# A change to a kernel

A Trainium2 kernel in raw Bass. Each change is traced through the code before it is run; then its result is given, and at the end why.

## The inputs

The reference program's inputs, by name, type and shape:

~~~text
x: float32 [32, 64, 256]
ctx_2048: float32 [32, 64, 256]
L0_attn_w_q: float32 [256, 2048]
L0_attn_b_q: float32 [2048]
L0_attn_w_k: float32 [256, 2048]
L0_attn_b_k: float32 [2048]
L0_attn_w_v: float32 [256, 2048]
L0_attn_b_v: float32 [2048]
L0_attn_w_o: float32 [2048, 256]
L0_attn_b_o: float32 [256]
L0_xattn_w: float32 [256]
L0_xattn_u: float32 [256]
L0_ffn_gate_w: float32 [16, 256]
L0_ffn_expert_up_w: float32 [16, 352, 256]
L0_ffn_expert_down_w: float32 [16, 256, 176]
L0_ffn_shared_up_w: float32 [704, 256]
L0_ffn_shared_down_w: float32 [256, 352]
L1_attn_Wq: float32 [256, 256]
L1_attn_Wk: float32 [256, 256]
L1_attn_Wv: float32 [256, 256]
L1_attn_Wout: float32 [256, 256]
L1_attn_lambda_q1: float32 [8]
L1_attn_lambda_k1: float32 [8]
L1_attn_lambda_q2: float32 [8]
L1_attn_lambda_k2: float32 [8]
L1_attn_rms_weight: float32 [16]
L1_xattn_decay: float32 []
L1_xattn_W_in: float32 [256, 256]
L1_xattn_b_in: float32 [256]
L1_xattn_W_out: float32 [256, 256]
L1_xattn_b_out: float32 [256]
L1_xattn_gamma: float32 [256]
L1_xattn_beta: float32 [256]
L1_ffn_weight: float32 [256, 256]
L1_ffn_rram_variation: float32 [256, 256]
~~~

## The kernel

This version passes the check below. Parts that the changes do not touch are left out, as marked.

~~~python
import numpy as np
import concourse.bass as bass
from concourse import mybir
from contextlib import ExitStack
BATCH, SEQ, DIM = 32, 64, 256
P = 128
KC = DIM // P
TOK = 256
NBLK = BATCH * SEQ // TOK
TC = TOK // P
BB = TOK // SEQ
NEG = -1e38
H0, D0 = 16, 128
GH = 4
# ... lines 15 to 49 left out
def attention_and_wkv(nc, x, ctx_ch, w_qkv, w_o, b_qkv, b_o, wkv_wu, ident_h, mask_h, x_mid):
# ... lines 51 to 55 left out
    with ExitStack() as st:
# ... lines 57 to 85 left out
        qk = sb("qk", [P, 2, GH, 2, TOK])
# ... lines 87 to 268 left out
        def _(pe):
# ... lines 270 to 300 left out
            def scores(n, par):
# ... lines 302 to 306 left out
                for c in range(TC):
                    for hh in range(GH):
                        for s in range(2):
                            t0 = c * P + s * SEQ
                            mm = nc.tensor.matmul(
                                p_score[SEQ * s:SEQ * s + SEQ, c * GH + hh, :],
                                qk[:, par, hh, 0, t0:t0 + SEQ], qk[:, par, hh, 1, t0:t0 + SEQ],
# ... lines 314 to 422 left out
        def _(act):
# ... lines 424 to 433 left out
            def copy_qk(n, g, hh, par):
# ... lines 435 to 438 left out
                for o in range(2):
                    ins = nc.scalar.activation(qk[:, par, hh, o, :],
# ... lines 441 to 732 left out
def experts_and_layer1(nc, x_mid, summary, w_up, w_down, gate, sel_h, w_qk, w_v, w_wo, lambdas,
# ... lines 734 to 739 left out
    with ExitStack() as st:
# ... lines 741 to 760 left out
        circ = sb("circ", [P, P])
# ... lines 762 to 768 left out
        xin = sb("xin", [P, TC, DIM])
        xres = sb("xres", [P, TC, DIM])
        xnm = sb("xnm", [P, TC, DIM])
        xtn = sb("xtn", [P, KC, TOK])
        xt_hi = sb("xt_hi", [P, KC, TOK], f32r)
        xt_lo = sb("xt_lo", [P, KC, TOK], f32r)
        silu = sb("silu", [P, 2, TOK])
        act_w = sb("act_w", [P, 2, 2, TOK])
        lg_t = sb("lg_t", [NEXP, TOK])
        lg = sb("lg", [P, TC, NEXP])
        r2 = sb("r2", [P, 5, TC])
        gpad = sb("gpad", [P, TC, 16])
        grep = sb("grep", [P, TC, 16])
        gtop = sb("gtop", [P, TC, 8])
        gsel = sb("gsel", [P, TC, 8])
        gmask = sb("gmask", [P, TC, 4])
        epad = sb("epad", [P, TC, 24])
        erep = sb("erep", [P, TC, 24])
        etop = sb("etop", [P, TC, 8])
        esel = sb("esel", [P, TC, 8])
        cw = sb("cw", [P, TC, NEXP])
        cw16 = sb("cw16", [P, TC, 3, 32], bf16)
        cw_t = sb("cw_t", [96, TOK], bf16)
        nstat = sb("nstat", [P, 5, TC, 6])
        nmv = sb("nmv", [P, 5, TC, 2])
        nrs = sb("nrs", [P, 5, TC])
        x3 = sb("x3", [P, TC, DIM])
        att = sb("att", [P, TC, DIM])
        xt1 = sb("xt1", [P, KC, TOK])
        bc = sb("bc", [P, TC, DIM])
        rope = sb("rope", [P, 2, TOK])
        q_bd = sb("q_bd", [P, 4, TC, P])
        UW = USUB * SEQ
        work = sb("work", [P, 5 * UW])
        k_bd = work[:, 0:2 * UW].rearrange("p (n a b) -> p n a b", n=2, b=SEQ)
        ex = work[:, 2 * UW:4 * UW].rearrange("p (n a b) -> p n a b", n=2, b=SEQ)
        k_st = work[:, 4 * UW:].rearrange("p (m c b) -> p m c b", m=4, b=SEQ)
        TW = 2 * KC * P
        stage = [work[:, n * 2 * TW:(n + 1) * 2 * TW] for n in range(2)]
        rmx = sb("rmx", [P, 2, USUB])
        rsm = sb("rsm", [P, USUB])
        rin = sb("rin", [P, 2, USUB])
        dif = sb("dif", [P, 2, USUB // 2 * SEQ])
        wt = sb("wt", [P, 2, 2, P])
        v_bd = sb("v_bd", [P, TC, 2, H1 // 2, 32])
        ss = sb("ss", [P, 2 * H1])
        ssr = sb("ssr", [P, 2 * H1])
        keep = sb("keep", [P, 2 * H1])
        xq = sb("xq", [P, TC, DIM], bf16)
        xq_t = sb("xq_t", [P, KC, TOK], bf16)
        xq_a = ex[:, 0, :, :].rearrange("p a b -> p (a b)")
        xq_b = ex[:, 1, :, :].rearrange("p a b -> p (a b)")
        sq = rope[:, :, :].rearrange("p a b -> p (a b)")
        att_t = rope
        x4 = wt[:, :, :, :].rearrange("p a b c -> p a (b c)")
        zn = dif
        p_g = pb("p_g", [P, 2, TOK])
        p_u = pb("p_u", [P, 2, TOK])
        p_c = pb("p_c", [P, 2, TOK])
        p_acc = pb("p_acc", [P, TC, DIM])
        p_s = [pb(f"p_s{n}", [P, 2 * TOK]) for n in range(2)]
        p_m = pb("p_m", [P, 2 * TOK])
        p_o = pb("p_o", [P, TC, DIM])
        names = """d_early f_done f_read f_chain g_read d_const d_w0 d_w1 d_x d_res d_bc d_out s_set set_chain const16 w_hi_done w_lo_done
            pre_done pre_read g_done u_done c_done tanh_done t_done a_done down_done x3_ready
            m_chain l_chain lnv0 lnv1 lnv2 lnv3 lnv4 lnr0 lnr1 lnr2 lnr3 lnr4 xn_ready xt_hi_done
            xt_split exg_done cw_ready n1_ready l_done l_read s_done s_read qk_ready
            kbd_ready inv1_ready scaled dif_ready pv_done o_read abs_done ss_ready
            ssr_ready att_ready xq_ready exp1_done""".split()
        S = {n: sem(n) for n in names}
        LAST = NBLK - 1
        NCONST = 13
        X_T, LG, LG_T, CW_T = range(4)
        NPRE = 4
        T1, VAL, CD, AT_T = 0, 1, 2, 2 + NUNIT
        NL = 3 + NUNIT
        XQ_T, FFN = range(2)
        NF = 2
        WOUT = 4 + NUNIT
        NS = 5 + NUNIT
# ... lines 849 to 867 stand in the diff
            for a in SCHED[p]:
                if a[0] in ("qk", "score", "wout"):
                    SPOS[a] = len(SPOS)
        assert SPOS[("wout",)] == WOUT
        def sequence(i, parts, moe, stage_of, pre_of, end):
            for p in range(NPAIR):
                if "experts" in parts:
                    moe(i, p)
                for what, *args in SCHED[p]:
                    if what.startswith("pre_"):
                        if "prepare" in parts and what in pre_of:
                            pre_of[what](i + 1, *args)
                    elif what.startswith("f_"):
                        if "finish" in parts and what in stage_of:
                            stage_of[what](i - 2, *args)
                    elif "attend" in parts and what in stage_of:
                        stage_of[what](i - 1, *args)
            if "experts" in parts:
                end(i)
        FIRST, SECOND = {"experts", "prepare"}, {"experts", "prepare", "attend"}
        FULL = {"experts", "prepare", "attend", "finish"}
        FINAL = {"experts", "attend", "finish"}
        DRAIN = [{"attend", "finish"}, {"finish"}]
        PRE = [a for p in range(NPAIR) for a in SCHED[p] if a[0].startswith("pre_")]
        UT = [(u // 4, u // 2 % 2, u % 2) for u in range(NUNIT)]
        block = st.enter_context(nc.Block())
        @block.sync
        def _(sp):
            def weights(p):
                w = slice(2 * p, min(2 * p + 2, FT))
                n = (w.stop - w.start) * TW
                wait(sp, S["w_lo_done"], p - 1)
                sp.dma_start(stage[p % 2][:, 0:n], w_up[:, 2 * p * TW:2 * p * TW + n]
                             ).then_inc(S[f"d_w{p % 2}"], 16)
                sp.dma_start(down[:, w, :], w_down[:, w, :]).then_inc(S[f"d_w{p % 2}"], 16)
            sp.dma_start(xin[:, :, :], mid_blk[0]).then_inc(S["d_x"], 16)
            sp.dma_start(ident[:, :], ident_h).then_inc(S["d_early"], 16)
            sp.dma_start(gate_w[:, :, :], gate).then_inc(S["d_early"], 16)
            weights(0)
            sp.dma_start(sel[:, :, :], sel_h).then_inc(S["d_early"], 16)
            weights(1)
            sp.wait_ge(S["xn_ready"], 1)
            sp.dma_start(xin[:, :, :], mid_blk[1]).then_inc(S["d_x"], 16)
            sp.dma_start(xres[:, :, :], mid_blk[0]).then_inc(S["d_res"], 16)
            for p in range(2, NPAIR):
                weights(p)
            for dst, src in ((rope_t, rope_h), (bd_mask, bd_mask_h), (circ, circ_h), (mask16, mask_h),
                             (qk_w, w_qk), (v_w, w_v), (wo_w, w_wo), (rms_c, rms_col)):
                sp.dma_start(dst.ap(), src).then_inc(S["d_const"], 16)
            sp.dma_start(gamma_r[:, :], gamma.partition_broadcast(P)).then_inc(S["d_const"], 16)
            sp.dma_start(beta_r[:, :], beta.partition_broadcast(P)).then_inc(S["d_const"], 16)
            sp.dma_start(lam[:, :, :].rearrange("p a b -> p (a b)"),
                         lambdas.partition_broadcast(P)).then_inc(S["d_const"], 16)
            sp.dma_start(att[:, :, :], w_ffn[:, 0]).then_inc(S["d_const"], 16)
            sp.dma_start(xt1[:, :, :], w_ffn[:, 1]).then_inc(S["d_const"], 16)
            def residual(i):
                sp.wait_ge(S["x3_ready"], i)
                sp.dma_start(xres[:, :, :], mid_blk[i]).then_inc(S["d_res"], 16)
            def store(b):
                sp.wait_ge(S["f_read"], NF * (b + 1))
                sp.dma_start(out_blk[b], bc[:, :, :]).then_inc(S["d_out"], 16)
            def load(i):
                sp.wait_ge(S["xn_ready"], i)
                sp.dma_start(xin[:, :, :], mid_blk[i]).then_inc(S["d_x"], 16)
            def summary_load(b):
                wait(sp, S["d_out"], 16 * b)
                for s in range(2):
                    sp.dma_start(bc[SEQ * s:SEQ * s + SEQ, :, :],
                                 sum_blk[b][s].partition_broadcast(SEQ)).then_inc(S["d_bc"], 16)
            residual(1)
            load(2)
            summary_load(0)
            with sp.Fori(2, LAST) as i:
                residual(i)
                store(i - 2)
                load(i + 1)
                summary_load(i - 1)
            residual(LAST)
            for i in range(LAST, NBLK + 2):
                store(i - 2)
                if i <= NBLK:
                    summary_load(i - 1)
            sp.wait_ge(S["d_out"], 16 * NBLK)
        @block.gpsimd
        def _(pool):
            pool.memset(half[:, :], -0.5).then_inc(S["s_set"], 1)
            pool.memset(q_bd[:, :, :, :], 0.0).then_inc(S["s_set"], 1)
            pool.memset(v_bd[:, :, :, :, :], 0.0).then_inc(S["s_set"], 1)
            pool.memset(cw16[:, :, :, :], 0.0).then_inc(S["s_set"], 1)
            pool.memset(gpad[:, :, :], -1.0).then_inc(S["s_set"], 1)
            pool.memset(gsel[:, :, :], -1.0).then_inc(S["s_set"], 1)
            pool.memset(epad[:, :, :], -1.0).then_inc(S["s_set"], 1)
            pool.memset(esel[:, :, :], -1.0).then_inc(S["s_set"], 1)
            pool.wait_ge(S["s_set"], 8)
            pool.memset(cw16[:, :, 0, NEXP:NEXP + 1], 1.0).then_inc(S["s_set"], 1)
            def power(n, b):
                pool.wait_ge(S[f"lnv{n}"], b + 1)
                pool.tensor_tensor(nrs[:, n, :], nmv[:, n, :, 1], half[:, 0:TC], ALU.pow
                                   ).then_inc(S[f"lnr{n}"], 1)
            def spread_keys(b, u):
                m, hf, c = UT[u]
                if u % 4 == 0:
                    pool.wait_ge(S["qk_ready"], 4 * b + (2 if m == 0 else 4))
                    if u == 0:
                        wait(pool, S["d_const"], 16 * NCONST)
                if u >= 2:
                    pool.wait_ge(S["s_done"], NS * b + SPOS[("score", u - 2)] + 1)
                else:
                    wait(pool, S["s_done"], NS * b)
                pool.tensor_tensor(
                    k_bd[:, u % 2, :, :],
                    k_st[:, 2 * m + hf, c, :].unsqueeze(1).broadcast_to([P, USUB, SEQ]),
                    bd_mask[:, :].unsqueeze(2).broadcast_to([P, USUB, SEQ]), ALU.mult
                ).then_inc(S["kbd_ready"], 1)
            def scale(b, u):
                pool.wait_ge(S["inv1_ready"], NUNIT * b + u + 1)
                if u >= 2:
                    pool.wait_ge(S["l_done"], NL * b + CD + u - 1)
                else:
                    wait(pool, S["l_done"], NL * b)
                    wait(pool, S["xq_ready"], b)
                pool.tensor_tensor(ex[:, u % 2, :, :], ex[:, u % 2, :, :],
                                   rin[:, u % 2, :].unsqueeze(2).broadcast_to([P, USUB, SEQ]),
                                   ALU.mult).then_inc(S["scaled"], 1)
                pool.wait_ge(S["scaled"], NUNIT * b + u + 1)
                pool.tensor_tensor(dif[:, u % 2, :].rearrange("p (a b) -> p a b", b=SEQ),
                                   ex[:, u % 2, 0:USUB:2, :], ex[:, u % 2, 1:USUB:2, :], ALU.add
                                   ).then_inc(S["dif_ready"], 1)
            def rms(b):
                pool.wait_ge(S["ss_ready"], b + 1)
                pool.tensor_tensor(ssr[:, :], ss[:, :], half[:, :], ALU.pow).then_inc(S["ssr_ready"], 1)
            def sum_stage(b, u):
                scale(b, u)
            def moe(i, p):
                pass
            stages = {"norm1": lambda b: power(1, b), "keys": spread_keys, "sum": sum_stage,
                      "rms": rms, "f_norm_z": lambda b: power(2, b), "f_norm_y": lambda b: power(3, b),
                      "f_norm_x": lambda b: power(4, b)}
            pres = {"pre_norm": lambda b: power(0, b)}
            def end(i):
                pass
            power(0, 0)
            sequence(0, FIRST, moe, stages, pres, end)
            sequence(1, SECOND, moe, stages, pres, end)
            with pool.Fori(2, LAST) as i:
                sequence(i, FULL, moe, stages, pres, end)
            sequence(LAST, FINAL, moe, stages, pres, end)
            for n in range(2):
                sequence(NBLK + n, DRAIN[n], moe, stages, pres, end)
        @block.tensor
        def _(pe):
            tenant = {"last": None}
            def split3(out, l_hi, l_lo, r_hi, r_lo, start, stop):
                nc.tensor.matmul(out, l_hi, r_hi, start=start, stop=False, skip_group_check=True)
                nc.tensor.matmul(out, l_hi, r_lo, start=False, stop=False, skip_group_check=True)
                return nc.tensor.matmul(out, l_lo, r_hi, start=False, stop=stop, skip_group_check=True)
            def bank_free():
                if tenant["last"] is not None:
                    pe.wait_ge(*tenant["last"])
# ... lines 1027 to 1060 left out
            def pre_cw(b):
# ... lines 1062 to 1115 left out
            def qk(b, n):
                m, which = n // 2, n % 2
                pe.wait_ge(S["l_read"], NL * b + T1 + 1)
                bank = s_bank(b, SPOS[("qk", n)])
# ... lines 1120 to 1125 left out
            def val(b):
# ... lines 1127 to 1132 left out
            def score(b, u):
                m, hf, c = UT[u]
                pe.wait_ge(S["kbd_ready"], NUNIT * b + u + 1)
                bank = s_bank(b, SPOS[("score", u)])
# ... lines 1137 to 1141 left out
            def circ_stage(b, u):
                pe.wait_ge(S["dif_ready"], NUNIT * b + u + 1)
                bank_free()
                for q in range(2):
                    mm = nc.tensor.matmul(p_m[:, q * P:q * P + P], dif[:, u % 2, q * P:q * P + P],
                                          circ[:, :], start=True, stop=True)
# ... lines 1148 to 1164 left out
            def wout(b):
# ... lines 1166 to 1192 left out
            stages = {"t1": t1, "qk": qk, "val": val, "score": score, "circ": circ_stage, "pv": pv,
                      "at": attn_t, "wout": wout, "f_xqt": xq_transpose, "f_ffn": ffn}
            pres = {"pre_xt": pre_xt, "pre_gate": pre_gate, "pre_soft": pre_soft, "pre_cw": pre_cw}
            pe.wait_ge(S["d_early"], 16 * 3)
            for what, in PRE:
                if what == "pre_cw":
# ... lines 1199 to 1212 left out
        def _(act):
# ... lines 1214 to 1225 left out
            def pre_cw(b):
# ... lines 1227 to 1245 left out
            def val(b):
# ... lines 1247 to 1255 left out
            def exp1(b, u):
                act.wait_ge(S["s_read"], NS * b + SPOS[("score", u)] + 1)
# ... lines 1258 to 1275 left out
            stages = {"t1": t1, "val": val, "score": exp1, "circ": circ_copy, "rms": rms, "at": at_copy}
            pres = {"pre_xt": pre_xt, "pre_gate": pre_gate, "pre_soft": pre_soft, "pre_cw": pre_cw}
# ... lines 1278 to 1306 left out
        def _(dve):
# ... lines 1308 to 1324 left out
            chains = {}
            def pre_norm(b):
# ... lines 1327 to 1329 left out
                chains["m"] = Chain(dve, S["m_chain"], b, M_STEPS)
                norm(chains["m"], 0, b, xin, xnm, "xn_ready")
            def pre_soft(b):
                ch = chains["m"]
# ... lines 1334 to 1339 left out
            def pre_top(b):
                ch = chains["m"]
# ... lines 1342 to 1384 left out
            def pre_cw(b):
# ... lines 1386 to 1396 left out
                dve.wait_ge(S["u_done"], n + 1)
                dve.wait_ge(S["g_read"], n + 1)
                wait(dve, S["down_done"], NPAIR * i + max(p - 1, 0))
                a = act_w[:, p % 2, 0:w, :]
                nc.vector.tensor_tensor(a, p_u[:, 0:w, :], silu[:, 0:w, :], ALU.mult
                                        ).then_inc(S["t_done"], 1)
                dve.wait_ge(S["c_done"], n + 1)
                dve.wait_ge(S["t_done"], n + 1)
                nc.vector.tensor_tensor(a, p_c[:, 0:w, :], a, ALU.mult).then_inc(S["a_done"], 1)
            def end(i):
                dve.wait_ge(S["down_done"], NPAIR * (i + 1))
                dve.wait_ge(S["d_res"], 16 * (i + 1))
                wait(dve, S["s_read"], NS * i)
                nc.vector.tensor_tensor(x3[:, :, :], p_acc[:, :, :], xres[:, :, :], ALU.add
                                        ).then_inc(S["x3_ready"], 1)
            def norm1(b):
                dve.wait_ge(S["x3_ready"], b + 1)
                wait(dve, S["n1_ready"], b)
                wait(dve, S["l_done"], NL * b)
                chains["l"] = Chain(dve, S["l_chain"], b, L_STEPS)
                norm(chains["l"], 1, b, x3, att, "n1_ready")
            def qk(b, n):
                ch = chains["l"]
                m, which = n // 2, n % 2
                dve.wait_ge(S["s_done"], NS * b + SPOS[("qk", n)] + 1)
                if n == 0:
                    wait(dve, S["s_done"], NS * b)
                else:
                    dve.wait_ge(S["qk_ready"], 4 * b + n)
                dst = rope[:, :, :].rearrange("p o (b t) -> p o b t", t=SEQ)
                bank = p_s[SPOS[("qk", n)] % 2][:, :].rearrange("p (o b t) -> p o b t", o=2, t=SEQ)
                for o in range(2):
                    ins = nc.vector.tensor_tensor(
                        dst[:, o], bank[:, o],
                        rope_t[:, o, :].unsqueeze(1).broadcast_to([P, BB, SEQ]), ALU.mult)
                    if o == 0:
                        ch.also(ins)
                ins.then_inc(S["s_read"], 1)
                dve.wait_ge(S["s_read"], NS * b + SPOS[("qk", n)] + 1)
                if which:
                    wait(dve, S["kbd_ready"], NUNIT * b)
                for hf in range(2):
                    for s in range(2):
                        rows, to = slice(SEQ * hf, SEQ * hf + SEQ), slice(SEQ * s, SEQ * s + SEQ)
                        src = rope[:, :, :].rearrange("p o (c s t) -> p o c s t", c=TC, s=2)
                        o_ap = (k_st[to, 2 * m + hf, :, :] if which
                                else q_bd[to, 2 * m + hf, :, SEQ * s:SEQ * s + SEQ])
                        ins = nc.vector.tensor_tensor(o_ap, src[rows, 0, :, s, :],
                                                      src[rows, 1, :, s, :], ALU.add)
                        if not (hf and s):
                            ch.also(ins)
                ins.then_inc(S["qk_ready"], 1)
            def score(b, u):
                ch = chains["l"]
                dve.wait_ge(S["s_done"], NS * b + SPOS[("score", u)] + 1)
                if u < 2:
                    wait(dve, S["xq_ready"], b)
                wait(dve, S["dif_ready"], NUNIT * b + max(u - 1, 0))
                bank = p_s[SPOS[("score", u)] % 2][:, :].rearrange("p (a b) -> p a b", b=SEQ)
                ch(nc.vector.tensor_reduce(rmx[:, u % 2, :], bank, AX.X, ALU.max))
                nc.vector.tensor_tensor(ex[:, u % 2, :, :], bank,
                                        rmx[:, u % 2, :].unsqueeze(2).broadcast_to([P, USUB, SEQ]),
                                        ALU.subtract).then_inc(S["s_read"], 1)
            def sums(b, u):
                ch = chains["l"]
                dve.wait_ge(S["exp1_done"], NUNIT * b + u + 1)
                wait(dve, S["scaled"], NUNIT * b + max(u - 1, 0))
                ch(nc.vector.tensor_reduce(rsm[:, :], ex[:, u % 2, :, :], AX.X, ALU.add))
                ch(nc.vector.reciprocal(rin[:, u % 2, :], rsm[:, :]))
                nc.vector.tensor_scalar(rin[:, u % 2, 1:USUB:2], rin[:, u % 2, 1:USUB:2],
                                        neg_lam[:, 0:1], None, ALU.mult).then_inc(S["inv1_ready"], 1)
            def rms(b):
                ch = chains["l"]
                dve.wait_ge(S["abs_done"], b + 1)
                ch(nc.vector.tensor_scalar(sq, sq, SUM_LIMIT ** 0.5, None, ALU.min))
                ch(nc.vector.tensor_tensor(sq, sq, sq, ALU.mult))
                ch(nc.vector.tensor_reduce(ss[:, :], sq.rearrange("p (h e) -> p h e", e=16),
                                           AX.X, ALU.add))
                ch.also(nc.vector.tensor_scalar(keep[:, :], ss[:, :], SUM_LIMIT, None, ALU.is_lt))
                ch(nc.vector.tensor_scalar(ss[:, :], ss[:, :], SUM_LIMIT, RMS_SCALE ** -2 / 16,
# ... lines 1477 to 1482 stand in the diff
                a3 = att[:, :, :].rearrange("p c (h e) -> p (c h) e", e=16)
                nc.vector.tensor_tensor(a3, a3, ssr[:, :].unsqueeze(2).broadcast_to([P, 2 * H1, 16]),
                                        ALU.mult).then_inc(S["att_ready"], 1)
            def wout(b):
                dve.wait_ge(S["s_done"], NS * b + WOUT + 1)
                nc.vector.tensor_tensor(x4, x3[:, :, :],
                                        p_s[WOUT % 2][:, :].rearrange("p (c d) -> p c d", c=TC),
                                        ALU.add).then_inc(S["s_read"], 1)
                chains["l"].end()
            def norm_z(b):
                chains["f"] = ch = Chain(dve, S["f_chain"], b, F_STEPS)
                dve.wait_ge(S["s_read"], NS * b + WOUT + 1)
                norm(ch, 2, b, x4, zn, None)
                dve.wait_ge(S["d_bc"], 32 * (b + 1))
                ch(nc.vector.tensor_tensor(zn[:, :, :], zn[:, :, :], bc[:, :, :], ALU.add))
            def norm_y(b):
                ch = chains["f"]
                norm(ch, 3, b, zn, zn, None)
                ch(nc.vector.tensor_tensor(zn[:, :, :], zn[:, :, :],
                                           gamma_r[:, :].unsqueeze(1).broadcast_to([P, TC, DIM]), ALU.mult))
                ch(nc.vector.tensor_tensor(zn[:, :, :], zn[:, :, :],
                                           beta_r[:, :].unsqueeze(1).broadcast_to([P, TC, DIM]), ALU.add))
                ch(nc.vector.tensor_tensor(x4, x4, zn[:, :, :], ALU.add))
            def norm_x(b):
                ch = chains["f"]
                norm(ch, 4, b, x4, zn, None)
                flat = zn[:, :, :].rearrange("p a b -> p (a b)")
                ch.also(nc.vector.tensor_scalar(xq_a, flat, TH_X, SC_X, ALU.is_gt, ALU.mult))
                ch(nc.vector.tensor_scalar(xq_b, flat, -TH_X, SC_X, ALU.is_lt, ALU.mult))
                nc.vector.tensor_tensor(xq[:, :, :].rearrange("p a b -> p (a b)"), xq_a, xq_b,
                                        ALU.subtract).then_inc(S["xq_ready"], 1)
                ch.end()
            def xq_copy(b):
                dve.wait_ge(S["f_done"], NF * b + XQ_T + 1)
                nc.vector.tensor_copy(xq_t[:, :, :].rearrange("p a b -> p (a b)"),
                                      p_m[:, :].bitcast(bf16)[:, 0:KC * TOK]
                                      ).then_inc(S["f_read"], 1)
            def ffn(b):
                dve.wait_ge(S["f_done"], NF * b + FFN + 1)
# ... lines 1522 to 1528 stand in the diff
                dve.wait_ge(S["d_const"], 16 * NCONST)
                ch = Chain(dve, S["set_chain"], 0, 0)
                ch(nc.vector.tensor_tensor(lam[:, 0:2, :], lam[:, 0:2, :], lam[:, 2:4, :], ALU.mult))
                ch(nc.vector.tensor_reduce(lam_s[:, 0:2], lam[:, 0:2, :], AX.X, ALU.add))
                dve.wait_ge(S["const16"], 2)
                ch(nc.vector.tensor_tensor(neg_lam[:, :], lam_s[:, 3:4], lam_s[:, 2:3], ALU.subtract))
                ch(nc.vector.tensor_scalar(neg_lam[:, :], neg_lam[:, :], -LAMBDA_INIT, None, ALU.add))
                ch(nc.vector.tensor_scalar(wo_w[:, :, :], wo_w[:, :, :], rms_c[:, 0:1], 1.0 - LAMBDA_INIT,
                                           ALU.mult, ALU.mult))
                w, r = att[:, :, :], dif[:, :, :]
                ch.also(nc.vector.tensor_scalar(r, w, TH_W, SC_W, ALU.is_gt, ALU.mult))
                ch(nc.vector.tensor_scalar(w, w, -TH_W, SC_W, ALU.is_lt, ALU.mult))
                ch(nc.vector.tensor_tensor(r, r, w, ALU.subtract))
                ch(nc.vector.tensor_tensor(r, r, xt1[:, :, :], ALU.add))
                for n in range(3):
                    ch(nc.vector.tensor_copy(ffn_w[:, n, :, :], r))
                    if n < 2:
                        ch(nc.vector.tensor_tensor(r, r, ffn_w[:, n, :, :], ALU.subtract))
            def weights_lo(p):
                dve.wait_ge(S["w_hi_done"], p + 1)
                w = slice(2 * p, min(2 * p + 2, FT))
                nc.vector.tensor_tensor(up_lo[:, w].rearrange("p a b c d -> p (a b c d)"),
                                        stage[p % 2][:, 0:(w.stop - w.start) * TW],
                                        up_hi[:, w].rearrange("p a b c d -> p (a b c d)").bitcast(f32),
                                        ALU.subtract).then_inc(S["w_lo_done"], 1)
            def moe_first(i, p):
                moe(i, p)
                if p + 2 < NPAIR:
                    weights_lo(p + 2)
            dve.wait_ge(S["s_set"], 9)
            for what, in PRE:
                if what in pres:
                    pres[what](0)
                if what in ("pre_soft", "pre_top"):
                    weights_lo(0 if what == "pre_soft" else 1)
            sequence(0, FIRST, moe_first, stages, pres, end)
            constants()
            sequence(1, SECOND, moe, stages, pres, end)
            with dve.Fori(2, LAST) as i:
                sequence(i, FULL, moe, stages, pres, end)
            sequence(LAST, FINAL, moe, stages, pres, end)
            for n in range(2):
                sequence(NBLK + n, DRAIN[n], moe, stages, pres, end)
def summaries(nc, ctx_tok, decay, reverse, seq_of, w_in, b_in, w_out, b_out, ident_h, summary):
    f32 = mybir.dt.float32
    ALU, ACT, AX = mybir.AluOpType, mybir.ActivationFunctionType, mybir.AxisListType
    NTILE = BATCH * SEQ // P
    with ExitStack() as st:
        def sb(name, shape, dt=f32):
            return st.enter_context(nc.sbuf_tensor("c_" + name, shape, dt))
        def sem(name):
            return st.enter_context(nc.semaphore("c_" + name))
        ctx = sb("ctx", [P, NTILE, DIM])
        lhs = sb("lhs", [P, NTILE, BATCH])
        rev = sb("rev", [P, SEQ])
        ident = sb("ident", [P, P])
        win = sb("win", [P, KC, DIM])
        wout = sb("wout", [P, KC, DIM])
        bias_in = sb("bias_in", [BATCH, DIM])
        bias_out = sb("bias_out", [BATCH, DIM])
        dk = sb("dk", [P, 2])
        kk = sb("kk", [P, SEQ])
        one = sb("one", [P, SEQ])
        g = sb("g", [P, SEQ])
        coeff = sb("coeff", [P, 1])
        total = sb("total", [P, 1])
        rows = sb("rows", [BATCH, DIM])
        cols = sb("cols", [P, KC, BATCH])
        p_sum = st.enter_context(nc.psum_tensor("c_p_sum", [BATCH, 2 * DIM], f32))
        p_t = st.enter_context(nc.psum_tensor("c_p_t", [P, 4 * P], f32))
        d_small, d_ctx, d_bias, d_sum = sem("d_small"), sem("d_ctx"), sem("d_bias"), sem("d_sum")
        ones_set, exp_done, chain = sem("ones_set"), sem("exp_done"), sem("chain")
        weighed, sum_done, rows_ready = sem("weighed"), sem("sum_done"), sem("rows_ready")
        t_done, cols_ready = sem("t_done"), sem("cols_ready")
        block = st.enter_context(nc.Block())
        @block.sync
        def _(sp):
            sp.dma_start(dk[:, 0:1], decay.partition_broadcast(P)).then_inc(d_small, 16)
            sp.dma_start(rev[:, :], reverse).then_inc(d_small, 16)
            sp.dma_start(lhs[:, :, :], seq_of).then_inc(d_small, 16)
# ... lines 1609 to 1611 left out
            sp.dma_start(wout[:, :, :], w_out).then_inc(d_bias, 16)
# ... lines 1613 to 1651 left out
        def _(pe):
# ... lines 1653 to 1659 left out
            for n in range(2):
# ... lines 1661 to 1667 left out
                for k in range(KC):
                    mm = nc.tensor.matmul(p_sum[:, half * DIM:half * DIM + DIM], cols[:, k, :],
                                          (win, wout)[n][:, k, :], start=k == 0, stop=k == KC - 1)
                mm.then_inc(sum_done, 1)
C_INS = ["ctx_tok", "decay", "reverse", "seq_of", "w_in", "b_in", "w_out", "b_out", "ident"]
B_INS = ["w_up", "w_down", "gate", "sel", "w_qk", "w_v", "w_wo", "lambdas", "rms_col", "gamma",
         "beta", "w_ffn", "rope", "bd_mask", "circ", "ident", "mask1"]
A_INS = ["x", "ctx_ch", "w_qkv", "w_o", "b_qkv", "b_o", "wkv_wu", "ident", "mask"]
def lay_out(inputs):
# ... lines 1677 to 1717 left out
    qk = [f["L1_attn_Wq"], f["L1_attn_Wq"][:, swap], f["L1_attn_Wk"], f["L1_attn_Wk"][:, swap]]
    put("w_qk", np.stack([rows(a) for a in qk], axis=1))
# ... lines 1720 to 1736 left out
    circ = (filt * np.cos(2 * np.pi * k * d[:, :, None] / SEQ)).sum(-1) / SEQ
    put("circ", np.kron(np.eye(2), circ).astype(np.float32))
# ... lines 1739 to 1764 left out
~~~

## The check

Each version is built for the chip and then run in the instruction-level simulator with its race detector on. The run must end, and the outputs must be finite and agree with the reference within bounds. A version can fail by a data race, a semaphore race, a deadlock, NaN or inf, wrong values, a read of memory that it has not written, or a refusal by the build. The simulator fills memory that was never written with NaN and refuses most reads of bytes that still belong to an earlier tile. The race detector takes semaphore waits and drains, with what follows from them, as order. Queue order serves between TensorE's matmuls and transposes, except in the row-tile case below; on another engine it does not order a compute instruction's write after an earlier compute instruction's read, whatever the distance. It also counts as data races, when nothing orders them, two engines on one PSUM bank and 32-partition quadrant, reads included; two matmuls from different row tiles of one tiling mode into one bank and quadrant; and two Pool instructions in which different Q7 cores both read or both write the same 16 partitions, the cores being counted from each operand's start partition. A wait on an engine's compute instruction covers its earlier compute instructions. Most reads of SBUF or PSUM bytes last written under another tensor's name are refused, padding included.

## Change 1, to the kernel above

~~~diff
--- before.py
+++ after.py
@@ -849,19 +849,19 @@
         SCHED = {
             0: [("norm1",), ("f_norm_z",)],
             1: [("t1",), ("f_norm_y",)],
-            2: [("f_norm_x",), ("qk", 0), ("qk", 1), ("val",), ("keys", 0), ("keys", 1)],
-            3: [("f_xqt",), ("score", 0), ("score", 1), ("qk", 2), ("qk", 3), ("keys", 2), ("keys", 3)],
-            4: [("f_ffn",), ("sum", 0), ("sum", 1), ("score", 2), ("score", 3), ("keys", 4), ("keys", 5)],
+            2: [("qk", 0), ("qk", 1), ("val",), ("keys", 0), ("keys", 1), ("f_norm_x",)],
+            3: [("qk", 2), ("qk", 3), ("score", 0), ("score", 1), ("keys", 2), ("keys", 3)],
+            4: [("f_xqt",), ("sum", 0), ("sum", 1), ("score", 2), ("score", 3), ("keys", 4), ("keys", 5)],
             5: [("pre_norm",), ("sum", 2), ("sum", 3), ("circ", 0), ("circ", 1),
-                ("score", 4), ("score", 5), ("keys", 6), ("keys", 7)],
+                ("score", 4), ("score", 5), ("keys", 6), ("keys", 7), ("f_ffn",)],
             6: [("pre_xt",), ("sum", 4), ("sum", 5), ("pv", 0), ("pv", 1), ("circ", 2), ("circ", 3),
                 ("score", 6), ("score", 7)],
             7: [("pre_gate",), ("sum", 6), ("sum", 7), ("pv", 2), ("pv", 3), ("circ", 4), ("circ", 5)],
             8: [("pre_soft",), ("pv", 4), ("pv", 5), ("circ", 6), ("circ", 7)],
             9: [("pre_top",), ("pv", 6), ("pv", 7)],
             10: [("rms",)],
-            11: [("at",)],
-            12: [("pre_cw",), ("wout",)],
+            11: [("rms_end",)],
+            12: [("pre_cw",), ("at",), ("wout",)],
         }
         SPOS = {}
         for p in range(NPAIR):
@@ -1477,6 +1477,8 @@
                                            ALU.min, ALU.mult))
                 nc.vector.tensor_scalar(ss[:, :], ss[:, :], 1e-5, None, ALU.add
                                         ).then_inc(S["ss_ready"], 1)
+            def rms_end(b):
+                ch = chains["l"]
                 dve.wait_ge(S["ssr_ready"], b + 1)
                 ch(nc.vector.tensor_tensor(ssr[:, :], ssr[:, :], keep[:, :], ALU.mult))
                 dve.wait_ge(S["o_read"], b + 1)
@@ -1522,7 +1524,7 @@
                 nc.vector.tensor_tensor(bc[:, :, :], p_m[:, :].rearrange("p (c d) -> p c d", c=TC),
                                         x4, ALU.add).then_inc(S["f_read"], 1)
             stages = {"norm1": norm1, "qk": qk, "score": score, "sum": sums, "rms": rms,
-                      "wout": wout, "f_norm_z": norm_z, "f_norm_y": norm_y, "f_norm_x": norm_x,
+                      "rms_end": rms_end, "wout": wout, "f_norm_z": norm_z, "f_norm_y": norm_y, "f_norm_x": norm_x,
                       "f_xqt": xq_copy, "f_ffn": ffn}
             pres = {"pre_norm": pre_norm, "pre_soft": pre_soft, "pre_top": pre_top, "pre_cw": pre_cw}
             def constants():
~~~

### Trace

1. Hunks in order.
 - SCHED: `f_norm_x` moves behind `keys 1` in p2. `qk 2/3` move ahead of `score 0/1` in p3. `f_xqt` goes from p3 to p4, and `f_ffn` from the head of p4 to the tail of p5. p11 becomes `rms_end`, and `at` joins p12 behind `pre_cw`. Touched: SPOS, banks `p_s[0/1]` and `p_m`, buffers `ex`, `dif`, `xq`, `wt`/`x4`, `rope`.
 - DVE `rms` is cut after `ss_ready`. The tail becomes `rms_end`, using `ssr`, `keep`, `att` and the "l" chain.
 - The DVE stage dictionary gains `rms_end`.

2. SPOS, counted. p2: qk0=0, qk1=1. p3: qk2=2, qk3=3, score0=4, score1=5. p4: score2=6, score3=7. p5: 8, 9. p6: 10, 11. p12: wout=12. `WOUT = 4 + NUNIT` with eight units is 12, so the assertion holds. NS=13. Parity alternates in PE order, and DVE reads in the same order qk2, qk3, score0, score1, so the `s_done`/`s_read` counts climb in step. The body of `s_bank` is left out.

3. Can the keys stall? `spread_keys(b,2)` waits `s_done >= 13b+4+1`. PE reaches score 0 after qk 2 and qk 3, which need `l_read` of T1 and free `p_s` banks. DVE frees those in p2 and p3. Score 0 needs `kbd_ready >= 8b+1`, and Pool's keys 0 needs `qk_ready >= 4b+2` and `s_done >= 13b`. For b=1 these are 6 and 13, both met earlier. No cycle here.

4. qk 2/3 write `q_bd[.., 2m+hf]` and `k_st[.., 2m+hf]` with m=1, halves 2 and 3. Scores 0..3 and keys 0..3 use m=0. The previous block's readers of m=1 are covered: `wait(dve, S["kbd_ready"], NUNIT * b)` for `k_st`, and `s_done >= 13b+3` for `q_bd`. This closes.

5. `f_norm_x` on block b-1 writes `xq_a`, `xq_b`, which are `ex[:,0]` and `ex[:,1]`. The next writer of `ex` is DVE `score(b,0)`, in p3, behind `wait(dve, S["xq_ready"], b)`. Trip i=2: b=1, and norm_x(0) has made `xq_ready` 1. It also reads `zn = dif`. Pool's `scale(b,0)` waits `xq_ready >= b` before writing `dif`. Both orders survive the move. The DVE order also keeps norm_x ahead of score, so those waits are satisfiable.

6. `f_xqt` in p4: the transpose reads `xq`, which is its own tensor, and norm_x of the next block comes a full pass later. `xq_copy` writes `xq_t` before `f_ffn` in p5. The NF counts keep XQ_T before FFN. Fine.

7. `rms_end`: DVE's last `rms` instruction raises `ss_ready`, Pool makes `ssr` and raises `ssr_ready`, and `rms_end` waits for it. `keep` was written through `ch.also` and followed by another chained step, so the split leaves chain order and count alone. PE, ACT and Pool have no key `rms_end`, and `what in stage_of` skips it. `at` follows in p12, and `wout` follows `at` on PE; the l order t1, val, circ 0..7, at is unchanged. With `at` now behind `pre_cw`, is `p_m` tenancy upset at the loop edge? The tenancy code is partly left out, but wout consumes `att_t`, which the at copy writes, so PE reaches the pass end with that copy already waited for, provided the unseen body waits as its operand requires.

8. `f_ffn` at the tail of p5. DVE `ffn(b)` computes `bc = p_m + x4`, and `x4 = wt[:, :, :, :].rearrange("p a b c -> p a (b c)")`. So `x4` is the whole of `wt`, [P,2,256]. It is made by DVE `wout(b)`, updated in norm_y and needed until `ffn(b)`. Who else writes `wt`? `circ_stage` puts two [P,P] results into `p_m[:, 0:256]`, and ACT's stage is `"circ": circ_copy`. Its body is left out, but the buffer for the pair, sized [P, 2 (u%2), 2 (q), P], is `wt`; no other declared tensor in view has that shape. So circ_copy(b,0) fills `wt[:,0]` and circ_copy(b,1) fills `wt[:,1]`.

9. Old order in pass i=2 (finish block 0, attend block 1): ffn(0) in p4, circ(1,0) in p5. `bank_free()` in circ made PE wait for `tenant["last"]`, the `f_read` of ffn(0), because both use `p_m`. That protected `x4`.

10. New order, i=2. p4: PE f_xqt(0), tenant becomes its `f_read`. p5: PE circ(1,0) waits `dif_ready >= 9`, then `bank_free()` for the xq copy only. Does `dif_ready` imply ffn? Pool's scale waits `inv1_ready`, `l_done`, `xq_ready >= 1`: none names ffn. So the matmul runs, ACT copies into `wt[:,0]`, PE circ(1,1) waits for that read, and ACT copies into `wt[:,1]`. Only then does PE issue ffn(0), and DVE adds `x4`. By then both halves of `x4` hold circulant outputs of block 1.

11. Is this a race or an ordered overwrite? ACT copy 0 → its `l_read` → PE circ 1. ACT copy 1 → `l_read` → `bank_free()` of ffn, the tenant being circ 1. PE ffn → `f_done` → DVE `dve.wait_ge(S["f_done"], NF * b + FFN + 1)`. The ACT writes are therefore ordered before the DVE read. On the earlier side, DVE norm_x's reads and norm_y's writes of `x4` reach ACT through `xq_ready` → scale → `dif_ready` → circ → `l_done`. Every pair has an order, so the detector has nothing to report here. `x4` and `wt` are one tensor, so no foreign-name refusal arises either. The values are finite.

12. Could ACT hold an unseen wait on `f_read >= NF*b` in circ_copy? Then ACT copy 0 would wait for ffn(b-1), PE would sit in circ 1's `bank_free()` ahead of ffn, and the kernel would hang. The printed code gives no such wait, and the old tenancy chain made it unnecessary.

13. Extent: trips i=2 to i=NBLK all have attend and finish together, so blocks 0 to NBLK-2 lose their residual `x4` in `out_blk`. Only the last block, finished alone at i=NBLK+1, keeps it. Such an error is far beyond rounding.

14. Weighing: SPOS, the keys, `ex`/`dif` reuse and the split of rms hold. The fault is `f_ffn` behind circ 0 and circ 1 while `x4` lives in `wt`, met in the first pass that has both parts. The forecast is wrong values, with a deadlock as the alternative if circ_copy carries its own `f_read` wait.

Verdict before the run: it gives wrong values (chance of passing: 5 in 100).

### Result

The version deadlocked.

~~~text
DeadlockException: Deadlock detected!
simulate(): machine quiescent with 15 timeline(s) still parked — deadlock:
  Core 0: DVE waits for SP, SP waits for DVE.
  The program has branches, so an instruction said to be still to come may never run.
  Core 0: DVE is stuck at I-8850 (RegisterAlu, just before kernel.py:1310): b_d_x (Sem168) is 48 and must be >= 64. SP I-4291 (DMACopy, kernel.py:931) would add 16, but comes 4 instructions after I-9883, where SP is stuck.
  Core 0: SP is stuck at I-9883 (FusedRegOps, just before kernel.py:928): b_f_read (Sem162) is 1 and must be >= 2. DVE I-8788 (TensorCopy, kernel.py:1519) adds 1 on each pass of its loop, and DVE is stuck in that loop at I-8850; 7 more instructions would add to it.
  Core 0: PE is stuck at I-6092 (Matmult, kernel.py:1146): b_l_read (Sem206) is 13 and must be >= 14. ACT I-7523 (Activation, kernel.py:1244) adds 1 on each pass of its loop, and ACT is stuck in that loop at I-7577; 32 more instructions would add to it.
  Core 0: PL is stuck at I-4468 (TensorTensor, kernel.py:965): b_lnv0 (Sem189) is 3 and must be >= 4. DVE I-8870 (TensorScalarPtr, kernel.py:1315) would 
~~~

## Trying a fix

DVE sits in `pre_norm(3)`, pass 2, slot 5: `b_d_x` is 48 and needs 16 * 4 = 64. The fourth load is SP's `load(3)`, behind `store(0)`, which needs `f_read` at NF * 1 = 2. It is 1, from `xq_copy(0)`. The second count comes from DVE `ffn(0)`, which the change put at the tail of slot 5, behind `pre_norm`. SP and DVE thus wait for each other; the message is cut after Pool's wait. The trace looked only at `wt` and missed this loop. PE's wait for `l_read` 14 = NL + CD + 1 shows it already at circ 1, ahead of ffn(0), so freeing only the load would not be enough. A repair has to put `f_ffn` before both `pre_norm` and circ 0. Moving it to the head of slot 5 does both; reordering SP alone would leave `f_ffn` behind circ 0.

~~~diff
--- before.py
+++ after.py
@@ -853,6 +853,6 @@
             3: [("qk", 2), ("qk", 3), ("score", 0), ("score", 1), ("keys", 2), ("keys", 3)],
             4: [("f_xqt",), ("sum", 0), ("sum", 1), ("score", 2), ("score", 3), ("keys", 4), ("keys", 5)],
-            5: [("pre_norm",), ("sum", 2), ("sum", 3), ("circ", 0), ("circ", 1),
-                ("score", 4), ("score", 5), ("keys", 6), ("keys", 7), ("f_ffn",)],
+            5: [("f_ffn",), ("pre_norm",), ("sum", 2), ("sum", 3), ("circ", 0), ("circ", 1),
+                ("score", 4), ("score", 5), ("keys", 6), ("keys", 7)],
             6: [("pre_xt",), ("sum", 4), ("sum", 5), ("pv", 0), ("pv", 1), ("circ", 2), ("circ", 3),
                 ("score", 6), ("score", 7)],
~~~

DVE now raises `f_read` to 2 before it asks for the fourth load, so `store(0)` and `load(3)` can go. On PE, circ 0 finds ffn as the tenant of `p_m`, so ACT's likely write of `wt` follows the read of `x4`. SPOS and all counts stay. The remaining risk is a left-out body that relied on `at` before `pre_cw`, above all the tenancy of `p_m` at the loop edge; the wait for `att_t` in wout should cover it. Chance of passing: 87 in 100.

The patched version passed the check.

The run confirms that with `f_ffn` at the head of slot 5 the loop ends and the outputs agree; it was not run on a chip. The patch cures the fault but gives up the tail placement. "The trace looked only at `wt`" is false: steps 2 to 7 checked SPOS, keys and other buffers. "Has to put `f_ffn` before both" is too strong: `load(i + 1)` before `store(i - 2)` frees `pre_norm`. The overwrite of `x4` is a guess at left-out `circ_copy`.

## Why change 1 failed

The rule comes from the code: a queue stops at its unmet wait, and everything issued behind that wait on the same queue stops too. In the passing kernel `("f_ffn",)` stood in slot 4, ahead of `pre_norm`, so SP could store and then load. A chip would hang too; the Trainium skill ("Debugging Trainium Hangs") lists an unsatisfiable set of semaphore waits as a cause of hangs.

The trace in hindsight. No step visited the sync queue. Steps 8 to 11 followed the late `f_ffn` through PE, ACT, Pool and DVE's `x4`, and step 11 took "PE ffn → `f_done` → DVE" as reachable. `pre_norm`, which the same slot 5 list prints before `f_ffn`, was never set against SP's order of store and load, though SP's lines are printed. The DVE wait on `d_x` stands in left-out lines; the message is what shows it.

Step 13's lost residual and step 14's forecast fail because ffn(0) never runs. The placement worry of steps 8 to 10 rests on the inference that `circ_copy` writes `wt`; its result was not reached. Step 10 also took ACT's read of circ 0 as done, while PE was parked at circ 1 waiting for it. The patched version removes that worry: ffn precedes circ 0 on PE, and `bank_free()` then waits for the read. Step 12 named a different possible hang. PE's parked place fits it, but the message as printed does not show what ACT waits for, so it is neither confirmed nor excluded. The SPOS and `qk_ready` counts recount correctly.

To carry over. When a stage is moved later in a shared schedule, list every queue that waits on its semaphore, DMA queues included. Check that nothing issued behind that wait is needed by a stage now ahead of the moved one, here `pre_norm` before `f_ffn`.
